# A change to a kernel

A Trainium2 kernel in Tile for eight cores. Each change is traced through the code before it is run; then its result is given, and at the end why.

## The inputs

From the reference program:

~~~python
kernel_name = 'mk_macaron_d1_jaxref_r8_ae5849'
~~~

The reference program's inputs, by name, type and shape, before any split over the cores:

~~~text
L0_attn_x: bfloat16 [1, 2048, 128]
L0_attn_Wqkv: bfloat16 [128, 384]
L0_attn_Wproj: bfloat16 [128, 128]
L0_ffn_Wqkv: bfloat16 [6, 128, 3072]
L0_ffn_q_scale: bfloat16 [6, 64]
L0_ffn_k_scale: bfloat16 [6, 64]
L0_ffn_Wo: bfloat16 [6, 1024, 128]
L0_ffn_ln_g: bfloat16 [6, 128]
L0_ffn_ln_b: bfloat16 [6, 128]
L0_ffn_W1: bfloat16 [6, 128, 682]
L0_ffn_b1: bfloat16 [6, 682]
L0_ffn_W2: bfloat16 [6, 341, 128]
L0_ffn_b2: bfloat16 [6, 128]
~~~

## The kernel

This version passes the check below. Parts that the changes do not touch are left out, as marked.

~~~python
import numpy as np
import ml_dtypes
import concourse.bass as bass
import concourse.tile as tile
from concourse import mybir
F32 = mybir.dt.float32
BF = mybir.dt.bfloat16
OP = mybir.AluOpType
AF = mybir.ActivationFunctionType
AX = mybir.AxisListType.X
DEPTH = 6
HALF = 341
NEG = -30000.0
SAFE = float(np.exp(40.0))
SHARD = ("core_a", "core_b", "hbm")
def input_shard_spec():
    return {
        "L0_attn_x": (None, SHARD, None),
        "L0_ffn_Wo": (None, SHARD, None),
    }
def _constants():
    p = np.arange(128)
# ... lines 23 to 30 left out
        for hf in range(2):
# ... lines 32 to 40 left out
    kk = p % 64
    mt = np.where((kk[:, None] >= i[None]) & (kk[:, None] <= i[None] + 32), 0.0, NEG)
    masks["maskt"] = mt
    ls = np.zeros((128, 32))
    ls[:64, :] = 1
    ls[:64, 1] = 0
    ls[64:, 1] = 1
    c["sums"] = ls
    sub = np.zeros((128, 4, 128))
    for j in range(4):
# ... lines 51 to 63 left out
    for r in range(8):
        tt = 256 * r + np.arange(256)
        fr = tt[None, :] * inv_freq[:, None]
        z = base[:, None] ** ((tt[None, :] - 1024) / 16.0)
        four = np.stack([np.cos(fr) * z, np.sin(fr) * z, np.cos(fr) / z, np.sin(fr) / z], 1)
        percore[r, :, :1024] = np.tile(four.reshape(32, 1024), (4, 1))
        full = np.zeros((128, 512))
        for g in range(2):
            for ch in range(2):
                for_s = masks["masks"].copy()
                for_t = masks["maskt"].copy()
                if r == 0 and ch == 0:
                    for_s[:32, :32] = NEG
                full[:, (2 * g + ch) * 64 : (2 * g + ch) * 64 + 64] = for_s
                for t2 in range(2):
                    m = for_t.copy()
                    if r == 0 and ch == 0 and t2 == 0:
                        m[:32] = NEG
                    o = 256 + 128 * t2 + (2 * g + ch) * 32
# ... lines 83 to 85 left out
    y = np.arange(3968) - 1920
    caus = np.where(y[None, :] <= p[:, None], 0.0, NEG)
    xx = np.arange(3968) - 1920
    caust = np.where(p[:, None] <= xx[None, :], 0.0, NEG)
    return const, offs, percore, caus.astype(ml_dtypes.bfloat16), caust.astype(ml_dtypes.bfloat16)
def kernel(tc, ins, outs):
# ... lines 92 to 102 left out
    with contextlib.ExitStack() as es:
        ec = es.enter_context
        cst = ec(tc.sbuf_pool(name="cst", bufs=1))
        fes = contextlib.ExitStack()
        def open_pools(n):
            return (
                fes.enter_context(tc.sbuf_pool(name=f"wk{n}", bufs=2)),
                fes.enter_context(tc.sbuf_pool(name=f"wkk{n}", bufs=4)),
                fes.enter_context(tc.psum_pool(name=f"ps{n}", bufs=4)),
                fes.enter_context(tc.psum_pool(name=f"pss{n}", bufs=2)),
            )
        wk, wk3, ps, ps2 = open_pools(0)
        ET = mybir.EngineType
        ENG = {ET.PE, ET.Activation, ET.DVE, ET.Pool}
        fes.enter_context(tc.manual_schedule(engines=ENG))
        V, S, G, T = nc.vector, nc.scalar, nc.gpsimd, nc.tensor
        def load_x():
            x0n = wk.tile([128, 2, 128], BF, name="x0n", tag="io", bufs=3)
            nc.sync.dma_start(out=x0n[:], in_=x_in.rearrange("o (t p) c -> p (o t) c", p=128))
            return x0n
        x0n = load_x()
        const = cst.tile(list(const_np.shape), BF, name="const")
        nc.sync.dma_start(out=const[:], in_=d_const[:, :])
        def C(name, n=None):
            a, b = offs[name]
            v = const[:, a:b]
            return v if n is None else v.rearrange("p (n m) -> p n m", n=n)
        core = cst.tile([128, 1536], BF, name="core")
        nc.sync.dma_start(out=core[:], in_=d_core[bass.ds(pid * 128, 128), :])
# ... lines 132 to 134 left out
        qrow = cst.tile([12, 64], BF, name="qrow")
        nc.scalar.dma_start(out=qrow[0:6, :], in_=ins["L0_ffn_q_scale"][:, :])
        nc.scalar.dma_start(out=qrow[6:12, :], in_=ins["L0_ffn_k_scale"][:, :])
        lnrow = cst.tile([12, 128], BF, name="lnrow")
        nc.scalar.dma_start(out=lnrow[0:6, :], in_=ins["L0_ffn_ln_g"][:, :])
        nc.scalar.dma_start(out=lnrow[6:12, :], in_=ins["L0_ffn_ln_b"][:, :])
        b2row = cst.tile([DEPTH, 128], BF, name="b2row")
        nc.scalar.dma_start(out=b2row[:], in_=ins["L0_ffn_b2"][:, :])
        b1r = cst.tile([DEPTH, 2, 342], BF, name="b1r")
        nc.gpsimd.memset(b1r[:], 0.0)
        nc.scalar.dma_start(out=b1r[:, :, 0:HALF], in_=ins["L0_ffn_b1"].rearrange("l (n h) -> l n h", n=2))
        wvwo = wk.tile([128, 2176], BF, name="wvwo", tag="wqkraw", bufs=2)
# ... lines 147 to 151 left out
        for l in range(DEPTH):
            a = wk.tile([128, 2176], BF, name="wqkraw", bufs=2)
            nc.sync.dma_start(out=a[:, 0:2048], in_=Wqkv[l, :, 0:2048])
            wqkraw.append(a)
            wqk.append(cst.tile([128, 2, 4, 2, 4, 32], BF, name=f"wqk{l}"))
            b = cst.tile([128, 2, 342], BF, name=f"w1p{l}")
# ... lines 158 to 160 left out
            d = cst.tile([114, 3, 128], BF, name=f"w2_{l}")
# ... lines 162 to 164 left out
        wattn = cst.tile([128, 384], BF, name="wattn")
        nc.sync.dma_start(out=wattn[:], in_=ins["L0_attn_Wqkv"][:, :])
        wproj = cst.tile([128, 128], BF, name="wproj")
        nc.sync.dma_start(out=wproj[:], in_=ins["L0_attn_Wproj"][:, :])
        eps = cst.tile([128, 1], F32, name="eps")
        G.memset(eps[:], 1e-5)
        tiny = cst.tile([128, 1], F32, name="tiny")
        G.memset(tiny[:], 1e-30)
        ones_bf = C("ones")
        NL = 2 * DEPTH
        rx = [cst.tile([128, 9, 34], BF, name=f"rx{i}") for i in range(DEPTH)] * 2
        rk = [cst.tile([128, 9, 2, 128], BF, name=f"rk{i}") for i in range(DEPTH)] * 2
        rf = [cst.tile([128, 9, 2], BF, name=f"rf{i}") for i in range(DEPTH)] * 2
# ... lines 178 to 181 left out
        wvo = cst.tile([128, 8, DEPTH, 2, 128], BF, name="wvo")
        xg = cst.tile([128, 8, 256], BF, name="xg")
        xgn = cst.tile([128, 8, 2, 128], BF, name="xgn")
        og = cst.tile([128, 8, 2, 128], BF, name="og")
        xs1 = [cst.tile([128, 290], BF, name=f"xs1_{i}") for i in range(2)]
        xs2 = [cst.tile([128, 258], BF, name=f"xs2_{i}") for i in range(2)]
# ... lines 188 to 192 left out
        flg = cst.tile([128, 8], BF, name="flg")
        shared.append(flg)
        def open_collective():
            cc = fes.enter_context(tc.collective(replica_groups=[list(range(8))], shared_outs=[t[:] for t in shared], sems=nsem))
            return cc, iter(cc.sems)
        cc, sem_iter = open_collective()
        good = cst.tile([128, 1], mybir.dt.int32, name="good")
        okay = cst.tile([128, 256], BF, name="okay")
        G.memset(okay[:], 1.0)
        def bcast(dst_ap, dst_tile, src, pat="R p f -> S p R f"):
            sem = next(sem_iter)
            cc.remote_dma_broadcast_einops(dst_ap, src, remote_sem=sem, repeat=pat)
            cc.wait_inc(sem, 16, acquire=[dst_tile[:]])
        tabs = [cst.tile([128, 8, 256], BF, name=f"tab{l}") for l in range(DEPTH)]
        lnc = cst.tile([128, 12], F32, name="lnc")
        lnbm = cst.tile([128, DEPTH, DEPTH], BF, name="lnbm")
        qsc = cst.tile([128, 2, 12], F32, name="qsc")
        x_stack = [cst.tile([128, 128], F32, name=f"xst{c}") for c in range(2)]
        x_res = [cst.tile([128, 128], F32, name=f"xrs{c}") for c in range(2)]
        gq = cst.tile([128, 128], BF, name="gq")
        wvp = cst.tile([128, 128], BF, name="wvp")
        def run(fast):
            x0 = x0n if fast else load_x()
            def prep_values():
                wvt = wk3.tile([128, DEPTH, 128], BF, name="wvt", tag="ysb")
                for q in range(2):
                    tp = ps.tile([128, 512], BF, name="tp", tag="sm")
# ... lines 220 to 222 left out
                for q in range(2):
                    pv = ps2.tile([128, 2, 512], F32, name="pv", tag="ss")
                    mine = wk3.tile([128, 3, 2, 128], BF, name="mine", tag="ysb")
# ... lines 226 to 231 left out
            def prep_small():
                tq = ps.tile([128, 512], BF, name="tq", tag="sm")
                T.transpose(tq[0:64, 0:12], qrow[:], ident[0:12, 0:12])
                T.transpose(tq[:, 16:28], lnrow[:], ident[0:12, 0:12])
                qst = cst.tile([64, 12], BF, name="qst")
# ... lines 237 to 241 left out
                qrep = ps.tile([128, 512], F32, name="qrep", tag="sm")
                sel4 = cst.tile([64, 2, 4, 32], BF, name="sel4")
# ... lines 244 to 250 left out
            def prep_weights(l):
                e = V if l == 0 else G
                raw = wqkraw[l][:, 0:2048].rearrange("c (q g r p f) -> c q g r p f", q=2, g=4, r=4, p=2)
                for qk in range(2):
                    for p_ in range(2):
                        e.tensor_copy(wqk[l][:, qk, :, p_, :, :], raw[:, qk, :, :, p_, :])
            def prep_layer(l):
                e = V if l == 0 else G
                t = tabs[l]
                for qk in range(2):
                    for p_ in range(2):
                        sc = qsc[:, p_, 6 * qk + l : 6 * qk + l + 1]
                        for j in range(2):
                            f = (8.0 if qk == 0 else 1.0) * (-1.0 if j == 1 and p_ == 1 else 1.0)
                            e.tensor_scalar(t[:, 4 * j + 2 * qk + p_, :], btab[:, 2 * qk + j, :], sc, f, OP.mult, OP.mult)
            def prep_bias():
                bp = ps2.tile([128, 2, 512], F32, name="bp", tag="ss")
                for l in range(DEPTH):
                    for n in range(2):
                        T.matmul(bp[0:DEPTH, n, 0:342], lhsT=lnbm[:, l, :], rhs=w1p[l][:, n, :], start=(l == 0), stop=(l == DEPTH - 1))
                V.tensor_tensor(b1r[:], bp[0:DEPTH, :, 0:342], b1r[:], OP.add)
            def prep_mid():
                wt = ps.tile([128, 512], BF, name="wt", tag="sm")
                for j in range(3):
                    T.transpose(wt[:, 128 * j : 128 * j + 128], wattn[:, 128 * j : 128 * j + 128], ident)
                wts = cst.tile([128, 384], BF, name="wts")
                V.tensor_copy(wts[:], wt[:, 0:384])
                gp = ps.tile([128, 512], F32, name="gp", tag="sm")
                T.matmul(gp[:, 0:128], lhsT=wts[:, 0:128], rhs=wts[:, 128:256], start=True, stop=True)
                T.matmul(gp[:, 128:256], lhsT=wts[:, 256:384], rhs=wproj[:], start=True, stop=True)
                V.tensor_scalar(gq[:], gp[:, 0:128], 128.0**-0.5, None, OP.mult)
                V.tensor_copy(wvp[:], gp[:, 128:256])
            def onehot(l):
                return ident[0:DEPTH, l : l + 1].broadcast_to([DEPTH, 128])
            def warm(dst):
                T.matmul(dst, lhsT=ident, rhs=mask, start=True, stop=True, skip_group_check=True)
            def layernorm(src_bf, dst, n=128, gain=None):
                xc = ps.tile([128, 512], F32, name="xc", tag="sm")
                T.matmul(xc[:, 0:n], lhsT=C("center"), rhs=src_bf, start=True, stop=True)
                sq = wk.tile([128, 128], BF, name="lnsq")
                S.activation(sq[:, 0:n], xc[:, 0:n], AF.Square)
                T.matmul(xc[:, 256 : 256 + n], lhsT=C("mean"), rhs=sq[:, 0:n], start=True, stop=True)
                lnv = wk.tile([128, 128], F32, name="lnv")
                S.activation(lnv[:, 0:n], xc[:, 256 : 256 + n], AF.Ln, bias=eps[:, 0:1])
                rstd = wk.tile([128, 128], F32, name="rstd")
                S.activation(rstd[:, 0:n], lnv[:, 0:n], AF.Exp, scale=-0.5)
                if gain is None:
                    V.tensor_tensor(dst, xc[:, 0:n], rstd[:, 0:n], OP.mult)
                else:
                    V.scalar_tensor_tensor(dst, xc[:, 0:n], gain, rstd[:, 0:n], OP.mult, OP.mult)
            def write_shift(dst, x, off, c):
                o = off + 128 * c
                V.tensor_copy(dst[0:64, o : o + 128], x[0:64, :])
                S.activation(dst[64:128, o + 1 : o + 129], x[64:128, :], AF.Copy)
            S.preload_act_table_set("natural_log_exp_and_others")
            def send_x(i):
                bcast(rx[i][:, 1:9, 0:33], rx[i], xs1[i % 2][:, 256:289])
            late = []
            def attention(i, l, xs, prep):
                tab = tabs[l]
                W = wqk[l]
                xsn = wk.tile([128, 2, 2, 128], BF, name="xsn")
                qkt, ysbs = {}, {}
                def halo_x():
                    V.tensor_copy(xs[64:128, 32:33], rx[i][64:128, bass.ds(pid, 1), 32:33].rearrange("p a t -> p (a t)"))
                    V.tensor_copy(xs[:, 0:32], rx[i][:, bass.ds(pid, 1), 0:32].rearrange("p a t -> p (a t)"))
                def values():
                    for c in (1, 0):
                        xt = ps.tile([128, 512], BF, name="xt", tag="sm")
                        for t in range(2):
                            T.transpose(xt[:, 128 * t : 128 * t + 128], xs[:, 128 * c + 32 * t : 128 * c + 32 * t + 128], ident)
                        S.activation(xsn[:, c, :, :].rearrange("p t f -> p (t f)"), xt[:, 0:256], AF.Copy, scale=-1.0 if fast else 1.0)
                sbs, rbss, sss, pns = {}, {}, {}, {}
                pqs, sqs, n2s, rots = {}, {}, {}, {}
                def project(g):
                    sb = wk.tile([128, 2, 2, 256], BF, name="sb", bufs=3)
                    sbs[g] = sb
                    pqs[g] = [ps.tile([128, 512], F32, name="pq", tag="sm") for _ in range(2)]
                    for c in (1, 0):
                        for qk in range(2):
                            for p_ in range(2):
                                o = p_ * 256 + 128 * c
                                T.matmul(
                                    pqs[g][qk][:, o : o + 128], lhsT=W[:, qk, g, p_, :, :].rearrange("c r f -> c (r f)"),
                                    rhs=xs[:, 32 + 128 * c : 160 + 128 * c], start=True, stop=True,
                                )
                def evacuate(g):
                    for qk in range(2):
                        (V.tensor_copy if g == 0 else S.copy)(sbs[g][:, qk, :, :].rearrange("p a t -> p (a t)"), pqs[g][qk][:])
                def square(g):
                    sqs[g] = wk.tile([128, 2, 2, 256], BF, name="sq", tag="t", bufs=5)
                    for qk in range(2):
                        S.activation(sqs[g][:, qk, :, :].rearrange("p a t -> p (a t)"), pqs[g][qk][:], AF.Square)
                def norms(g):
                    if g % 2 == 0:
                        n2s[g // 2] = ps2.tile([128, 2, 512], F32, name="n2", tag="ss")
                    n2 = n2s[g // 2][:, g % 2, :].rearrange("p (q t) -> p q t", q=2)
                    for p_ in range(2):
                        T.matmul(n2, lhsT=C("headsum"), rhs=sqs[g][:, :, p_, :], start=(p_ == 0), stop=(p_ == 1))
                def invnorm(g):
                    n2 = n2s[g // 2][:, g % 2, :].rearrange("p (q t) -> p q t", q=2)
                    rbs = wk.tile([128, 2, 256], BF, name="rbs")
                    rbss[g] = rbs
                    ln2 = wk.tile([128, 2, 256], F32, name="ln2", bufs=1)
                    S.activation(ln2[:], n2, AF.Ln, bias=tiny[:, 0:1])
                    S.activation(rbs[:], ln2[:], AF.Exp, scale=-0.5)
                    tail(g)
                def spin(g):
                    us = []
                    for j in range(2):
                        u_ = wk.tile([128, 2, 2, 256], BF, name=f"u{j}", tag="t", bufs=5)
                        V.tensor_tensor(u_[:].rearrange("p q a t -> p (q a t)"), sbs[g][:].rearrange("p q a t -> p (q a t)"), tab[:, 4 * j : 4 * j + 4, :].rearrange("p n t -> p (n t)"), OP.mult)
                        us.append(u_)
                    V.tensor_tensor(us[0][:], us[0][:], us[1][:, :, ::-1, :], OP.add)
                    rots[g] = us[0]
                def place(g):
                    u = g // 2
                    if g % 2 == 0:
                        qkt[u] = wk.tile([128, 2, 2, 2, 288], BF, name="qkt")
                    rbc = wk.tile([128, 2, 256], BF, name="rbc")
                    V.tensor_scalar(rbc[:], rbss[g][:], 1e12, None, OP.min)
                    V.tensor_tensor(qkt[u][:, g % 2, :, :, 32:288], rots[g][:], rbc[:].unsqueeze(2).broadcast_to([128, 2, 2, 256]), OP.mult)
                ksends = {}
                def tail(g):
                    u = g // 2
                    if g % 2 == 0:
                        ksends[u] = wk.tile([128, 2, 2, 32], BF, name="ksend")
                    kt = sbs[g][:, 1, :, 224:256]
                    t0 = wk.tile([128, 2, 32], BF, name="t0", bufs=1)
                    t1 = wk.tile([128, 2, 32], BF, name="t1", bufs=1)
                    G.tensor_tensor(t0[:], kt, tab[:, 2:4, 224:256], OP.mult)
                    G.tensor_tensor(t1[:], kt, tab[:, 6:8, 224:256], OP.mult)
                    kn = wk.tile([128, 2, 32], BF, name="kn", bufs=1)
                    G.tensor_tensor(kn[:], t0[:], t1[:, ::-1, :], OP.add)
                    rt = wk.tile([128, 32], BF, name="rt", bufs=1)
                    G.tensor_scalar(rt[:], rbss[g][:, 1, 224:256], 1e12, None, OP.min)
                    G.tensor_tensor(ksends[u][:, g % 2, :, :], kn[:], rt[:].unsqueeze(1).broadcast_to([128, 2, 32]), OP.mult)
                    if g % 2 == 1:
                        bcast(rk[i][:, 1:9, u, :], rk[i], ksends[u][:].rearrange("p g a t -> p (g a t)"))
                def halo_k(u):
                    G.tensor_copy(
                        qkt[u][:, :, 1, :, 0:32],
                        rk[i][:, bass.ds(pid, 1), u, :].rearrange("p o (g a t) -> p (o g) a t", g=2, a=2),
                    )
                def scores(u, rr):
                    ss = ps2.tile([128, 2, 512], F32, name="ss")
                    sss[u, rr] = ss
                    m0 = 256 if fast else 0
                    for b in range(2):
                        T.matmul(ss[:, b, m0:512], lhsT=ident, rhs=mask[:, m0:512], start=True, stop=False, skip_group_check=True)
                    for kind in (1,) if fast else (0, 1):
                        for c in (1, 0):
                            for g in range(2):
                                for a in range(2):
                                    for w in (3, 2, 1, 0):
                                        for b in range(2):
                                            r = 2 * rr + b
                                            rows = slice(32 * r, 32 * r + 32)
                                            t0 = 128 * c + 32 * w
                                            q_ = qkt[u][rows, g, 0, a, 32 + t0 : 64 + t0]
                                            k_ = qkt[u][rows, g, 1, a, t0 : t0 + 64]
                                            t, hf = w % 2, w // 2
                                            if kind == 0:
                                                o = 64 * (2 * g + c)
                                                T.matmul(
                                                    ss[32 * w : 32 * w + 32, b, o : o + 64], lhsT=q_, rhs=k_,
                                                    start=False, stop=False, tile_position=(32 * r, 32 * w), skip_group_check=True,
                                                )
                                            else:
                                                o = 256 + 128 * t + 32 * (2 * g + c)
                                                T.matmul(
                                                    ss[64 * hf : 64 * hf + 64, b, o : o + 32], lhsT=k_, rhs=q_,
                                                    start=False, stop=fast, tile_position=(32 * r, 64 * hf), skip_group_check=True,
                                                )
                pes, lnls, lps, rls, rlu = {}, {}, {}, {}, {}
                def rowmax(u, rr):
                    ss = sss[u, rr]
                    nm = wk.tile([128, 8], BF, name="nm")
                    V.tensor_reduce(nm[:].rearrange("p (b n) -> p b n", b=2), ss[:, :, 0:256].rearrange("p b (n k) -> p b n k", n=4), AX, OP.max, negate=True)
                    dm = wk.tile([128, 8, 32], BF, name="dm", bufs=1)
                    (G if u == 0 else V).tensor_tensor(dm[:], C("i32").unsqueeze(1).broadcast_to([128, 8, 32]), nm[:].unsqueeze(2).broadcast_to([128, 8, 32]), OP.mult)
                    for b in range(2):
                        for t in range(2):
                            o = 256 + 128 * t
                            T.matmul(ss[:, b, o : o + 128], lhsT=C("lsel", 2)[:, t, :], rhs=dm[:, 4 * b : 4 * b + 4, :].rearrange("p n i -> p (n i)"), start=False, stop=False, skip_group_check=True)
                    pe = wk.tile([128, 2, 256], BF, name="pe")
                    pes[u, rr] = pe
                    S.activation(pe[:], ss[:, :, 256:512], AF.Exp)
                def sums(u, rr):
                    ss, pe = sss[u, rr], pes[u, rr]
                    lp = ps.tile([128, 512], F32, name="lp", tag="sm")
                    for j in range(4):
                        b, t = j // 2, j % 2
                        T.matmul(lp[32 * j : 32 * j + 32, 0:128], lhsT=C("sums"), rhs=pe[:, b, 128 * t : 128 * t + 128], start=True, stop=True, tile_position=(0, 32 * j))
                    lnl = wk.tile([128, 128], BF, name="lnl")
                    lnls[u, rr] = lnl
                    S.activation(lnl[:], lp[:, 0:128], AF.Ln)
                def divide(u, rr):
                    ss, lnl = sss[u, rr], lnls[u, rr]
                    for j in range(4):
                        b, t = j // 2, j % 2
                        o = 256 + 128 * t
                        T.matmul(ss[:, b, o : o + 128], lhsT=C("sub", 4)[:, j, :], rhs=lnl[:], start=False, stop=True, skip_group_check=True)
                    pn = wk.tile([128, 2, 2, 2, 2, 32], BF, name="pn")
                    pns[u, rr] = pn
                    S.activation(pn[:].rearrange("p b t g c n -> p b (t g c n)"), ss[:, :, 256:512], AF.Exp)
                def softmax(u, rr):
                    ss = sss[u, rr]
                    pe = wk.tile([128, 2, 256], BF, name="pe")
                    pes[u, rr] = pe
                    S.activation(pe[:], ss[:, :, 256:512], AF.Exp)
                    lp = ps.tile([128, 512], F32, name="lp", tag="sm")
                    lps[u, rr] = lp
                    for j in range(4):
                        b, t = j // 2, j % 2
                        T.matmul(lp[32 * j : 32 * j + 32, 0:128], lhsT=C("sums"), rhs=pe[:, b, 128 * t : 128 * t + 128], start=True, stop=True, tile_position=(0, 32 * j))
                def invert(u, rr):
                    lp = lps[u, rr]
                    if rr == 0:
                        rlu[u] = wk.tile([128, 2, 128], BF, name="rl", bufs=1)
                    rl = rlu[u][:, rr, :]
                    if u == 0:
                        lnl = wk.tile([128, 128], F32, name="lnf", bufs=1)
                        S.activation(lnl[:], lp[:, 0:128], AF.Ln)
                        S.activation(rl, lnl[:], AF.Exp, scale=-1.0)
                    else:
                        with nc.allow_low_precision(reason="bf16 reciprocal row sums"):
                            V.reciprocal(rl, lp[:, 0:128])
                    if u == 0 and rr == 1:
                        check(rlu[u][:].rearrange("p r n -> p (r n)"))
                    rb = ps.tile([128, 512], F32, name="rb", tag="sm")
                    rls[u, rr] = rb
                    for j in range(4):
                        T.matmul(rb[:, 128 * j : 128 * j + 128], lhsT=C("sub", 4)[:, j, :], rhs=rl, start=True, stop=True, skip_group_check=True)
                def scale(u, rr):
                    pn = wk.tile([128, 2, 2, 2, 2, 32], BF, name="pn")
                    pns[u, rr] = pn
                    V.tensor_tensor(pn[:].rearrange("p b t g c n -> p (b t g c n)"), pes[u, rr][:].rearrange("p b n -> p (b n)"), rls[u, rr][:], OP.mult)
                def weigh(u, rr):
                    pn = pns[u, rr]
                    ysb = wk3.tile([128, 2, 512], BF, name="ysb")
                    ysbs[u, rr] = ysb
                    for hf in range(2):
                        y = ps.tile([128, 512], F32, name="y", tag="sm")
                        for c in range(2):
                            for t in range(2):
                                o = (2 * c + t) * 128
                                T.matmul(
                                    y[:, o : o + 128].rearrange("p (b g n) -> p b g n", b=2, g=2),
                                    lhsT=xsn[64 * hf : 64 * hf + 64, c, t, :],
                                    rhs=pn[64 * hf : 64 * hf + 64, :, t, :, c, :],
                                    start=True, stop=True,
                                )
                        (S.copy if hf == 0 or (fast and u == 0) else V.tensor_copy)(ysb[:, hf, :], y[:])
                acc = []
                def project_out(u, rr):
                    first, last = (u, rr) == (0, 0), (u, rr) == (1, 1)
                    if first:
                        acc.append(ps.tile([128, 512], F32, name="po", tag="sm"))
                    po = acc[0]
                    for b in range(2):
                        for g in range(2):
                            h = 4 * (2 * u + g) + 2 * rr + b
                            T.matmul(
                                po[:, 0:256].rearrange("p (w i) -> p w i", w=8),
                                lhsT=wvo[:, h // 2, l, h % 2, :],
                                rhs=ysbs[u, rr][:].rearrange("p f (ct k i) -> p (f ct) k i", ct=4, k=4)[:, :, 2 * b + g, :],
                                start=first and b == 0 and g == 0, stop=last and b == 1 and g == 1,
                            )
                def finish():
                    po = acc[0]
                    pov = po[:, 0:256].rearrange("p (f c n) -> p f c n", f=2, c=2)
                    for c in (1, 0):
                        xv = x_stack[c][:].rearrange("p (f n) -> p f n", f=2)
                        V.tensor_tensor(xv, pov[:, :, c, :], xv, OP.add)
                        write_shift(xs2[i % 2], x_stack[c], 0, c)
                        if c == 1:
                            bcast(rf[i][:, 1:9, 0:1], rf[i], xs2[i % 2][:, 256:257])
                halo_x()
                project(0)
                project(1)
                square(0)
                evacuate(0)
                evacuate(1)
                if fast and i == 0:
                    prep_layer(0)
                norms(0)
                square(1)
                spin(0)
                project(2)
                invnorm(0)
                norms(1)
                spin(1)
                evacuate(2)
                square(2)
                place(0)
                project(3)
                invnorm(1)
                norms(2)
                place(1)
                evacuate(3)
                square(3)
                spin(2)
                values()
                invnorm(2)
                prep()
                halo_k(0)
                scores(0, 0)
                norms(3)
                place(2)
                invnorm(3)
                scores(0, 1)
                spin(3)
                place(3)
                if fast:
                    softmax(0, 0)
                    softmax(0, 1)
                    halo_k(1)
                    invert(0, 0)
                    invert(0, 1)
                    scores(1, 0)
                    scores(1, 1)
                    scale(0, 0)
                    weigh(0, 0)
                    scale(0, 1)
                    weigh(0, 1)
                    softmax(1, 0)
                    project_out(0, 0)
                    softmax(1, 1)
                    invert(1, 0)
                    project_out(0, 1)
                    invert(1, 1)
                    scale(1, 0)
                    weigh(1, 0)
                    scale(1, 1)
                    weigh(1, 1)
                    project_out(1, 0)
                    project_out(1, 1)
                    finish()
                    late.append(lambda: check(rlu[1][:].rearrange("p r n -> p (r n)")))
                    return
                rowmax(0, 0)
                rowmax(0, 1)
                sums(0, 0)
                sums(0, 1)
                divide(0, 0)
                divide(0, 1)
                halo_k(1)
                weigh(0, 0)
                scores(1, 0)
                weigh(0, 1)
                scores(1, 1)
                project_out(0, 0)
                rowmax(1, 0)
                rowmax(1, 1)
                project_out(0, 1)
                sums(1, 0)
                sums(1, 1)
                divide(1, 0)
                divide(1, 1)
                weigh(1, 0)
                weigh(1, 1)
                project_out(1, 0)
                project_out(1, 1)
                finish()
            def ffn(i, l, last):
                xs = xs2[i % 2]
                gate, xns, hps = {}, {}, {}
                for c in (1, 0):
                    if c == 0:
                        V.tensor_copy(xs[64:128, 0:1], rf[i][64:128, bass.ds(pid, 1), 0:1].rearrange("p a t -> p (a t)"))
                    xn = wk.tile([128, 128], BF, name="xn")
                    layernorm(xs[:, 128 * c : 128 * c + 128], xn[:], gain=lnc[:, l : l + 1])
                    xns[c] = xn
                    hps[c] = ps2.tile([128, 2, 512], F32, name="hp", tag="ss")
                    for n in (1, 0):
                        for j in range(3):
                            T.matmul(hps[c][0:114, n, 128 * j : 128 * j + 128], lhsT=b1r[:, n, 114 * j : 114 * j + 114], rhs=onehot(l), start=(j == 0), stop=False, skip_group_check=True)
                for c in (1, 0):
                    for n in (1, 0):
                        for j in range(3):
                            T.matmul(hps[c][0:114, n, 128 * j : 128 * j + 128], lhsT=w1p[l][:, n, 114 * j : 114 * j + 114], rhs=xns[c][:], start=False, stop=True, skip_group_check=True)
                while late:
                    late.pop()()
                for c in (1, 0):
                    gate[c] = wk.tile([114, 384], BF, name="gl")
# ... lines 637 to 640 left out
                for c in (1, 0):
                    hhs[c] = wk.tile([114, 3, 128], BF, name="hh")
                    V.tensor_tensor(hhs[c][:].rearrange("p j t -> p (j t)"), hps[c][0:114, 0, 0:384], gate[c][:], OP.mult)
                    po = ps.tile([128, 512], F32, name="pf", tag="sm")
                    pos[c] = po
                    T.matmul(po[:, 0:128], lhsT=b2row[:], rhs=onehot(l), start=True, stop=False)
                    for j in range(3):
                        n = 114 if j < 2 else 113
                        T.matmul(po[:, 0:128], lhsT=w2[l][0:n, j, :], rhs=hhs[c][0:n, j, :], start=False, stop=(j == 2))
                for c in (1, 0):
                    V.tensor_tensor(x_stack[c][:], pos[c][:, 0:128], x_stack[c][:], OP.add)
                    if not last:
                        write_shift(xs1[(i + 1) % 2], x_stack[c], 32, c)
                        if c == 1:
                            send_x(i + 1)
            def check(rl):
                clip = wk.tile([128, 256], BF, name="clip", bufs=1)
                G.tensor_scalar(clip[:], rl, 1.0 / SAFE, SAFE, OP.max, OP.min)
                G.tensor_tensor(clip[:], clip[:], rl, OP.subtract)
                G.tensor_scalar(clip[:], clip[:], 0.0, None, OP.is_equal)
                G.tensor_tensor(okay[:], okay[:], clip[:], OP.mult)
            def ln_plain(dst, c):
                xb = wk.tile([128, 128], BF, name="xb")
                V.tensor_copy(xb[:], x_res[c][:])
                layernorm(xb[:], dst)
            def stack(s):
# ... lines 667 to 675 left out
                for l in range(DEPTH):
                    i = s * DEPTH + l
                    def prep():
                        if fast and s == 0 and l == 0:
                            prep_values()
                            prep_bias()
                        if fast and s == 0 and l == 2:
                            prep_mid()
                        if fast and s == 0 and l + 1 < DEPTH:
                            prep_weights(l + 1)
                            prep_layer(l + 1)
# ... lines 687 to 690 left out
                    if fast and i == NL - 1:
                        mine = wk.tile([128, 1], BF, name="mine")
# ... lines 693 to 695 left out
                    if fast and i == NL - 1:
                        fp = ps.tile([128, 512], F32, name="fp", tag="sm")
                        T.matmul(fp[:, 0:8], lhsT=ones_bf, rhs=flg[:], start=True, stop=True)
                        count = wk.tile([128, 1], F32, name="count")
# ... lines 700 to 703 left out
            xt0 = ps.tile([128, 512], BF, name="xt0", tag="sm")
# ... lines 705 to 709 left out
            if not fast:
                caus = wk.tile([128, 2176], BF, name="caus", tag="wqkraw", bufs=2)
                nc.sync.dma_start(out=caus[:], in_=d_caus[:, bass.ds(1792 - pid * 256, 2176)])
            caust = wk.tile([128, 2176], BF, name="caust", tag="wqkraw", bufs=2)
            nc.sync.dma_start(out=caust[:], in_=d_caust[:, bass.ds(pid * 256, 2176)])
            xh = wk.tile([128, 256], BF, name="xh", tag="io", bufs=3)
# ... lines 716 to 718 left out
            tp = ps.tile([128, 512], BF, name="tpm", tag="sm")
            for c in range(2):
                T.transpose(tp[:, 128 * c : 128 * c + 128], xh[:, 128 * c : 128 * c + 128], ident)
            xhn = wk.tile([128, 256], BF, name="xhn", tag="io", bufs=3)
            V.tensor_copy(xhn[:], tp[:, 0:256])
            bcast(xgn[:].rearrange("p r a b -> p r (a b)"), xgn, xhn[:])
            qp = ps.tile([128, 512], F32, name="qp", tag="sm")
            T.matmul(qp[:, 0:256], lhsT=gq[:], rhs=xh[:], start=True, stop=True)
            qm = wk.tile([128, 256], BF, name="qm", tag="io", bufs=3)
# ... lines 728 to 730 left out
            for t in () if fast else range(2):
                mx = wk.tile([128, 2], F32, name="mx")
                for j in range(2):
                    sp = ps2.tile([128, 2, 512], F32, name="sp", tag="ss")
# ... lines 735 to 739 left out
                nmx = wk.tile([128, 1], F32, name="nmx")
                V.tensor_reduce(nmx[:], mx[:], AX, OP.max, negate=True)
                dm = wk.tile([128, 128], BF, name="dmm")
                V.tensor_scalar(dm[:], ident, nmx[:, 0:1], None, OP.mult)
                dms.append(dm)
            acc = ps.tile([128, 512], F32, name="acc", tag="sm")
            lacc = ps.tile([128, 512], F32, name="lacc", tag="sm")
            pms = {}
            def mid_scores(kq):
                st = ps2.tile([128, 2, 512], F32, name="st", tag="ss")
                for j in range(4):
                    kt = 4 * kq + j
                    dst = st[:, j // 2, 256 * (j % 2) : 256 * (j % 2) + 256]
                    o = 1920 - 128 * kt
                    T.matmul(dst, lhsT=ident, rhs=caust[:, o : o + 256], start=True, stop=False, skip_group_check=True)
                    T.matmul(dst, lhsT=xgf[:, 128 * kt : 128 * kt + 128], rhs=qm[:], start=False, stop=fast, skip_group_check=True)
                    for t in () if fast else range(2):
                        T.matmul(dst[:, 128 * t : 128 * t + 128], lhsT=ones_bf, rhs=dms[t][:], start=False, stop=True, skip_group_check=True)
                pms[kq] = wk3.tile([128, 4, 256], BF, name="pm", tag="ysb")
                S.activation(pms[kq][:].rearrange("p k q -> p (k q)"), st[:].rearrange("p b q -> p (b q)"), AF.Exp)
            def mid_weigh(kq):
                for j in range(4):
                    kt = 4 * kq + j
                    T.matmul(acc[:, 0:256], lhsT=xgn[:, kt // 2, kt % 2, :], rhs=pms[kq][:, j, :], start=(kt == 0), stop=(kt == 15))
                    T.matmul(lacc[:, 0:256], lhsT=ones_bf, rhs=pms[kq][:, j, :], start=(kt == 0), stop=(kt == 15))
# ... lines 765 to 769 left out
            lnrl = wk.tile([128, 2, 256], BF, name="lnrl", tag="ln2", bufs=1)
# ... lines 771 to 774 left out
            ym = wk.tile([128, 256], BF, name="ym", tag="io", bufs=3)
            V.tensor_tensor(ym[:], acc[:, 0:256], lnrl[:, 1, :], OP.mult)
            om = ps.tile([128, 512], F32, name="om", tag="sm")
# ... lines 778 to 781 left out
            xo = wk.tile([128, 256], BF, name="xo", tag="io", bufs=3)
            for c in (1, 0):
                V.tensor_copy(xo[:, 128 * c : 128 * c + 128], x_res[c][:])
            to = ps.tile([128, 512], BF, name="to", tag="sm")
            for c in range(2):
                T.transpose(to[:, 128 * c : 128 * c + 128], xo[:, 128 * c : 128 * c + 128], ident)
            xon = wk.tile([128, 256], BF, name="xon", tag="io", bufs=3)
# ... lines 789 to 804 left out
~~~

## The check

Each version is built for the chip and then run in the instruction-level simulator with its race detector on. The run must end, and the outputs must be finite and agree with the reference within bounds. A version can fail by a data race, a semaphore race, a deadlock, NaN or inf, wrong values, a read of memory that it has not written, or a refusal by the build. The simulator fills memory that was never written with NaN and refuses most reads of bytes that still belong to an earlier tile. Tile gives a tile its slot at its first write; tiles of one tag take their slots in the order in which the code first writes them, while other ready work may be reordered; a deadlock over slots is found when the kernel is built.

## Change 1, to the kernel above

~~~diff
--- before.py
+++ after.py
@@ -107,7 +107,7 @@
         def open_pools(n):
             return (
                 fes.enter_context(tc.sbuf_pool(name=f"wk{n}", bufs=2)),
-                fes.enter_context(tc.sbuf_pool(name=f"wkk{n}", bufs=4)),
+                fes.enter_context(tc.sbuf_pool(name=f"wkk{n}", bufs=3)),
                 fes.enter_context(tc.psum_pool(name=f"ps{n}", bufs=4)),
                 fes.enter_context(tc.psum_pool(name=f"pss{n}", bufs=2)),
             )
@@ -321,7 +321,7 @@
                             T.transpose(xt[:, 128 * t : 128 * t + 128], xs[:, 128 * c + 32 * t : 128 * c + 32 * t + 128], ident)
                         S.activation(xsn[:, c, :, :].rearrange("p t f -> p (t f)"), xt[:, 0:256], AF.Copy, scale=-1.0 if fast else 1.0)
                 sbs, rbss, sss, pns = {}, {}, {}, {}
-                pqs, sqs, n2s, rots = {}, {}, {}, {}
+                pqs, sqs, n2s, rots, tails = {}, {}, {}, {}, []
                 def project(g):
                     sb = wk.tile([128, 2, 2, 256], BF, name="sb", bufs=3)
                     sbs[g] = sb
@@ -354,7 +354,6 @@
                     ln2 = wk.tile([128, 2, 256], F32, name="ln2", bufs=1)
                     S.activation(ln2[:], n2, AF.Ln, bias=tiny[:, 0:1])
                     S.activation(rbs[:], ln2[:], AF.Exp, scale=-0.5)
-                    tail(g)
                 def spin(g):
                     us = []
                     for j in range(2):
@@ -370,23 +369,39 @@
                     rbc = wk.tile([128, 2, 256], BF, name="rbc")
                     V.tensor_scalar(rbc[:], rbss[g][:], 1e12, None, OP.min)
                     V.tensor_tensor(qkt[u][:, g % 2, :, :, 32:288], rots[g][:], rbc[:].unsqueeze(2).broadcast_to([128, 2, 2, 256]), OP.mult)
-                ksends = {}
-                def tail(g):
-                    u = g // 2
-                    if g % 2 == 0:
-                        ksends[u] = wk.tile([128, 2, 2, 32], BF, name="ksend")
-                    kt = sbs[g][:, 1, :, 224:256]
-                    t0 = wk.tile([128, 2, 32], BF, name="t0", bufs=1)
-                    t1 = wk.tile([128, 2, 32], BF, name="t1", bufs=1)
-                    G.tensor_tensor(t0[:], kt, tab[:, 2:4, 224:256], OP.mult)
-                    G.tensor_tensor(t1[:], kt, tab[:, 6:8, 224:256], OP.mult)
-                    kn = wk.tile([128, 2, 32], BF, name="kn", bufs=1)
-                    G.tensor_tensor(kn[:], t0[:], t1[:, ::-1, :], OP.add)
-                    rt = wk.tile([128, 32], BF, name="rt", bufs=1)
-                    G.tensor_scalar(rt[:], rbss[g][:, 1, 224:256], 1e12, None, OP.min)
-                    G.tensor_tensor(ksends[u][:, g % 2, :, :], kn[:], rt[:].unsqueeze(1).broadcast_to([128, 2, 32]), OP.mult)
-                    if g % 2 == 1:
-                        bcast(rk[i][:, 1:9, u, :], rk[i], ksends[u][:].rearrange("p g a t -> p (g a t)"))
+                def tail_project():
+                    kp = ps.tile([128, 512], F32, name="kp", tag="sm")
+                    for g in range(4):
+                        for p_ in range(2):
+                            o = 64 * g + 32 * p_
+                            T.matmul(
+                                kp[:, o : o + 32], lhsT=W[:, 1, g, p_, :, :].rearrange("c r f -> c (r f)"),
+                                rhs=xs[:, 256:288], start=True, stop=True, skip_group_check=True,
+                            )
+                    kt = wk.tile([128, 4, 2, 32], BF, name="kt", bufs=1)
+                    ksq = wk.tile([128, 4, 2, 32], BF, name="ksq", bufs=1)
+                    S.activation(ksq[:].rearrange("p g a t -> p (g a t)"), kp[:, 0:256], AF.Square)
+                    V.tensor_copy(kt[:].rearrange("p g a t -> p (g a t)"), kp[:, 0:256])
+                    tails.extend((kp, ksq, kt))
+                def tail_send():
+                    kp, ksq, kt = tails
+                    t1 = wk.tile([128, 4, 2, 32], BF, name="t1", bufs=1)
+                    kn = wk.tile([128, 4, 2, 32], BF, name="kn", bufs=1)
+                    tb = [tab[:, n : n + 2, 224:256].unsqueeze(1).broadcast_to([128, 4, 2, 32]) for n in (2, 6)]
+                    G.tensor_tensor(kn[:], kt[:], tb[0], OP.mult)
+                    G.tensor_tensor(t1[:], kt[:], tb[1], OP.mult)
+                    G.tensor_tensor(kn[:], kn[:], t1[:, :, ::-1, :], OP.add)
+                    n2 = kp[:, 256:384].rearrange("p (g t) -> p g t", g=4)
+                    for p_ in range(2):
+                        T.matmul(n2, lhsT=C("headsum"), rhs=ksq[:, :, p_, :], start=(p_ == 0), stop=(p_ == 1), skip_group_check=True)
+                    kln = wk.tile([128, 4, 32], F32, name="kln", tag="lnv", bufs=2)
+                    S.activation(kln[:], n2, AF.Ln, bias=tiny[:, 0:1])
+                    rt = wk.tile([128, 4, 32], BF, name="rt", bufs=1)
+                    S.activation(rt[:], kln[:], AF.Exp, scale=-0.5)
+                    G.tensor_scalar(rt[:], rt[:], 1e12, None, OP.min)
+                    ksend = wk.tile([128, 4, 2, 32], BF, name="ksend")
+                    G.tensor_tensor(ksend[:], kn[:], rt[:].unsqueeze(2).broadcast_to([128, 4, 2, 32]), OP.mult)
+                    bcast(rk[i][:, 1:9, :, :].rearrange("p r u n -> p r (u n)"), rk[i], ksend[:].rearrange("p g a t -> p (g a t)"))
                 def halo_k(u):
                     G.tensor_copy(
                         qkt[u][:, :, 1, :, 0:32],
@@ -425,9 +440,9 @@
                 pes, lnls, lps, rls, rlu = {}, {}, {}, {}, {}
                 def rowmax(u, rr):
                     ss = sss[u, rr]
-                    nm = wk.tile([128, 8], BF, name="nm")
+                    nm = wk.tile([128, 8], BF, name="nm", bufs=1)
                     V.tensor_reduce(nm[:].rearrange("p (b n) -> p b n", b=2), ss[:, :, 0:256].rearrange("p b (n k) -> p b n k", n=4), AX, OP.max, negate=True)
-                    dm = wk.tile([128, 8, 32], BF, name="dm", bufs=1)
+                    dm = wk.tile([128, 8, 32], BF, name="dm", tag="clip", bufs=1)
                     (G if u == 0 else V).tensor_tensor(dm[:], C("i32").unsqueeze(1).broadcast_to([128, 8, 32]), nm[:].unsqueeze(2).broadcast_to([128, 8, 32]), OP.mult)
                     for b in range(2):
                         for t in range(2):
@@ -469,13 +484,9 @@
                     if rr == 0:
                         rlu[u] = wk.tile([128, 2, 128], BF, name="rl", bufs=1)
                     rl = rlu[u][:, rr, :]
-                    if u == 0:
-                        lnl = wk.tile([128, 128], F32, name="lnf", bufs=1)
-                        S.activation(lnl[:], lp[:, 0:128], AF.Ln)
-                        S.activation(rl, lnl[:], AF.Exp, scale=-1.0)
-                    else:
-                        with nc.allow_low_precision(reason="bf16 reciprocal row sums"):
-                            V.reciprocal(rl, lp[:, 0:128])
+                    lnl = wk.tile([128, 128], F32, name="lnf", bufs=1)
+                    S.activation(lnl[:], lp[:, 0:128], AF.Ln)
+                    S.activation(rl, lnl[:], AF.Exp, scale=-1.0)
                     if u == 0 and rr == 1:
                         check(rlu[u][:].rearrange("p r n -> p (r n)"))
                     rb = ps.tile([128, 512], F32, name="rb", tag="sm")
@@ -501,7 +512,7 @@
                                     rhs=pn[64 * hf : 64 * hf + 64, :, t, :, c, :],
                                     start=True, stop=True,
                                 )
-                        (S.copy if hf == 0 or (fast and u == 0) else V.tensor_copy)(ysb[:, hf, :], y[:])
+                        (S.copy if hf == 0 else V.tensor_copy)(ysb[:, hf, :], y[:])
                 acc = []
                 def project_out(u, rr):
                     first, last = (u, rr) == (0, 0), (u, rr) == (1, 1)
@@ -526,14 +537,16 @@
                         write_shift(xs2[i % 2], x_stack[c], 0, c)
                         if c == 1:
                             bcast(rf[i][:, 1:9, 0:1], rf[i], xs2[i % 2][:, 256:257])
+                tail_project()
                 halo_x()
                 project(0)
-                project(1)
                 square(0)
                 evacuate(0)
-                evacuate(1)
                 if fast and i == 0:
                     prep_layer(0)
+                tail_send()
+                project(1)
+                evacuate(1)
                 norms(0)
                 square(1)
                 spin(0)
@@ -548,41 +561,41 @@
                 invnorm(1)
                 norms(2)
                 place(1)
+                halo_k(0)
                 evacuate(3)
                 square(3)
                 spin(2)
+                invnorm(2)
+                norms(3)
+                spin(3)
+                invnorm(3)
+                place(2)
                 values()
-                invnorm(2)
                 prep()
-                halo_k(0)
                 scores(0, 0)
-                norms(3)
-                place(2)
-                invnorm(3)
                 scores(0, 1)
-                spin(3)
                 place(3)
+                halo_k(1)
                 if fast:
                     softmax(0, 0)
                     softmax(0, 1)
-                    halo_k(1)
+                    scores(1, 0)
                     invert(0, 0)
                     invert(0, 1)
-                    scores(1, 0)
                     scores(1, 1)
                     scale(0, 0)
+                    scale(0, 1)
+                    softmax(1, 0)
+                    softmax(1, 1)
                     weigh(0, 0)
-                    scale(0, 1)
+                    invert(1, 0)
                     weigh(0, 1)
-                    softmax(1, 0)
-                    project_out(0, 0)
-                    softmax(1, 1)
-                    invert(1, 0)
-                    project_out(0, 1)
                     invert(1, 1)
                     scale(1, 0)
+                    project_out(0, 0)
+                    scale(1, 1)
                     weigh(1, 0)
-                    scale(1, 1)
+                    project_out(0, 1)
                     weigh(1, 1)
                     project_out(1, 0)
                     project_out(1, 1)
@@ -595,7 +608,6 @@
                 sums(0, 1)
                 divide(0, 0)
                 divide(0, 1)
-                halo_k(1)
                 weigh(0, 0)
                 scores(1, 0)
                 weigh(0, 1)
~~~

### Trace

1. Hunks in order.
 - `wkk` pool: bufs 4 to 3; its tag is `ysb` (`ysb`, `wvt`, `mine`, `pm`).
 - `tails` list added per attention call.
 - `invnorm` loses `tail(g)`.
 - Old `tail` becomes `tail_project` (PSUM `kp` on tag `sm`; `kt`, `ksq`) and `tail_send` (`t1`, `kn`, `kln` on tag `lnv`, `rt`, `ksend`, one `bcast` into `rk[i]` in place of two).
 - `rowmax`: `nm` bufs 1; `dm` moves to tag `clip`.
 - `invert`: Ln/Exp for both u.
 - `weigh`: evacuation engine for hf 1.
 - Call order: tail first, `halo_k`, `norms(3)`, `spin(3)`, `place`, `values` and the fast softmax chain reordered; `halo_k(1)` earlier on the slow path.

2. Does `xs[:, 256:288]` hold the old tail tokens? The old tail used `sbs[g][:, 1, :, 224:256]`, and `project` maps token t to column 32+t, so tokens 224..255 are columns 256..287. `write_shift(..., 32, 1)` has o=160: partitions 0-63 get columns 160..287, partitions 64-127 get 161..288. All are written before the layer. `halo_x` writes only 0..31, plus 32 on the upper half, so reading before it loses nothing. The first layer's writer is in `stack`, partly left out; `send_x` already reads columns 256..288 of that buffer.

3. Values and layout. `kp` column 64g+32p_ matches `kt` [4,2,32]. The tables are `tab[2:4]` and `tab[6:8]`, as before, with `t1[:, :, ::-1, :]` swapping p_. `n2` sums `ksq[:, :, 0, :]` and `ksq[:, :, 1, :]` through `headsum`, as `norms` does; Exp(-0.5 Ln) and the 1e12 clamp are kept. The sent row is index 64g+32a+t; with u=g//2 that is 128u+64(g%2)+32a+t, exactly what `halo_k` unpacks by `(g a t)`. The destination `p r (u n)` is [128,8,256], the shape `xgn` already uses. The contents agree.

4. Is `tab` ready at `tail_send` for i=0? `prep_layer(0)` precedes `tail_send()`. The later layers of the first fast stack get theirs from `prep()` one layer earlier. `W` is read by `tail_project` just before `project(0)`, with only `halo_x` between, which writes no weights.

5. PSUM inside `kp`: eight single matmuls with `start=True` share one bank. By the Trainium skill's PSUM page, `first_mm` clears bits, not data, so columns 0..255 survive. The `n2` group at 256..383 starts once and accumulates once, with no other matmul in that bank between. `S.activation(ksq...)` and `V.tensor_copy(kt...)` both read the bank, and the later matmuls write it; could they collide? All are accesses to one tile, and Tile serializes two engines on one bank of one tensor. `square(0)`/`evacuate(0)` have the same two-engine read on `pq`.

6. Operand legality. The Pool operations touch `kt`, `kn`, `t1`, `tab`, `rt`, `ksend`, all SBUF. Their patterns are at most three free dims: broadcast table [4 step 0, 2, 32], reversed [4,2,32], `rt` [4, 2 step 0, 32]. PSUM is read only by ACT and DVE. The in-place `kn` addition reads and writes the same partitions.

7. Tag `sm`, 4 slots. `kp` takes one, `project(0)` two, `project(1)` needs two. By then `square(0)` and `evacuate(0)` free the first pair, and the Ln in `tail_send` frees `kp`; all come earlier in code. `project(2)` and `project(3)` come after the squares and evacuations of groups 0 and 1. `values` needs two slots; groups 2 and 3 are evacuated by then.

8. Fast chain on `sm`. lp00, lp01, rb00, rb01 fill 4, with lp00 and lp01 freed by the Ln in `invert`. `scale(0,0)` and `scale(0,1)` free the rb pair. lp10 and lp11 take two, and `weigh(0,0)` uses two and frees them. `invert(1,0)` frees lp10 and takes rb10. At `weigh(0,1)` rb10 and lp11 are live plus two `y`: exactly 4. Would a strict rotation hand `y` the slot of lp11, released only in `invert(1,1)`? Slots come from a free pool; the old chain held `po` across more than four later `sm` tiles and could not build under rotation. The two slots of `weigh(0,0)` are free, so no cycle. Then rb11 follows the Ln of lp11, `po` follows `scale(1,0)`, and `weigh(1,0)` has `po` plus two.

9. Tag `ss`, 2 slots. `n2[0]` ends at `invnorm(1)`, `n2[1]` at `invnorm(3)`, both now before `prep()` and `scores(0,0)`, so `pv` and `bp` find more room. `scores(1,0)` follows `softmax(0,0)`, whose Exp is the last reader of ss00; `scores(1,1)` follows `softmax(0,1)`.

10. SBUF tags in the new order.
 - `t` (5): u0 of group 2 lives past `spin(3)`; at `spin(3)` only that tile plus two new ones are needed, as `sq` 3 ended at `norms(3)`.
 - `rbs` (2): rbs2 and rbs3 together are exactly 2, after `place(1)`.
 - `sb` (3): sb3 follows `spin(0)`.
 - `pe` (2): pe10 after `scale(0,0)`, pe11 after `scale(0,1)`.
 - `pn` (2): pn10 and pn11 follow both `weigh(0,*)`.
 - `rl` (1): u=1's first write comes after u=0's matmuls and `check`. The late check of u=1 is popped in `ffn`, before the next layer's `invert`.

11. `ysb` with 3 slots: (0,0), (0,1), then `project_out(0,0)`, (1,0), `project_out(0,1)`, (1,1); three suffice. Slow path: `project_out(0,0)` and `(0,1)` both precede `weigh(1,0)`. `prep_values` shows `wvt` plus two `mine`, three tiles; its inner lines are left out. `pm` is driven by left-out lines, so its order is not guessed.

12. `clip`: `dm` is 256 BF, the same 512 bytes; writes and reads are finished per `rowmax`. `nm` with one buffer is read by `dm` before the next reduce. `kln` is 512 bytes, as `lnv`.

13. SBUF bytes per partition. Removed: ksend 512, t0/t1/kn 384, rt 64, one nm on the slow path (16, or 32 padded), one `wkk` slot 2048. Added: kt, ksq, t1, kn 2048, rt 256, ksend 1024. That is 3328 added against 3008 removed on the fast path and 3040 on the slow, so the total grows by about 300 bytes. PSUM stays 4×1 + 2×2 = 8 banks.

14. Communication. Each rank takes one fewer semaphore per layer, all in the same order; the `nsem` lines are left out, but demand only falls. `cc.wait_inc(sem, 16, acquire=[dst_tile[:]])` covers the whole `rk[i]`, and both `halo_k` calls come after it. `halo_k(0)` follows `place(0)`, which creates `qkt[0]`; `halo_k(1)` follows `place(2)`, which creates `qkt[1]`; both precede their scores. Can a peer's earlier send at i+6 overwrite `rk[i]` while it is still read? Its xs depends on layer i+5, whose `halo_x` waited on every rank's `send_x(i+5)`, and that depends on each rank's scores of layer i. It cannot.

15. Cross-engine waiting. Pool issues `tail_send` before any `halo_k`; ACT's Ln waits on PE, PE on `project(0)`, and that on `halo_x`, fed by the previous layer's `send_x`. No later local work is needed, and the peers follow the same order.

16. Forecast: no fault is found in the printed lines. The riskiest new accesses are the single broadcast into `rk[i]` and the tight four slots at `weigh(0,1)`. The first is closed by the whole-tile `acquire`, the second by `weigh(0,0)`'s own evacuation. What remains open is unseen slot use of `ysb` and semaphore bookkeeping. A pass is expected.

Verdict before the run: it passes the check (chance of passing: 86 in 100).

### Result

The version passed the check.

## Why change 1 passed

A near version read memory that it had not written, or went out of bounds:

~~~text
concourse.bass_interp.WorkerFailure: Worker process crashed during simulation: 1 (exit code 1), 3 (exit code 1), 4 (exit code 1), 5 (exit code 1), 7 (exit code 1)
Worker 1 raised RuntimeError: Attempt to read data for sbuf tensor tab0_259 (id: 71) accessed memory that's uninitialized
(The other workers' errors are in this exception's `raised`, and on stderr.)
~~~

From that version to this one:

~~~diff
--- before.py
+++ after.py
@@ -383,4 +383,7 @@
                     S.activation(ksq[:].rearrange("p g a t -> p (g a t)"), kp[:, 0:256], AF.Square)
                     V.tensor_copy(kt[:].rearrange("p g a t -> p (g a t)"), kp[:, 0:256])
+                    tails.extend((kp, ksq, kt))
+                def tail_send():
+                    kp, ksq, kt = tails
                     t1 = wk.tile([128, 4, 2, 32], BF, name="t1", bufs=1)
                     kn = wk.tile([128, 4, 2, 32], BF, name="kn", bufs=1)
@@ -389,7 +392,4 @@
                     G.tensor_tensor(t1[:], kt[:], tb[1], OP.mult)
                     G.tensor_tensor(kn[:], kn[:], t1[:, :, ::-1, :], OP.add)
-                    tails.extend((kp, ksq, kn))
-                def tail_send():
-                    kp, ksq, kn = tails
                     n2 = kp[:, 256:384].rearrange("p (g t) -> p g t", g=4)
                     for p_ in range(2):
@@ -543,9 +543,9 @@
                 square(0)
                 evacuate(0)
+                if fast and i == 0:
+                    prep_layer(0)
                 tail_send()
                 project(1)
                 evacuate(1)
-                if fast and i == 0:
-                    prep_layer(0)
                 norms(0)
                 square(1)
~~~

The place most likely to break was the table read of the moved tail. In the first fast layer `tab` is `tabs[0]`, first written by `prep_layer(0)`; `tail_send` reads it through `tb`, that is `tab[:, n : n + 2, 224:256]`. Two things keep the order here: the reads stand in `tail_send`, not in `tail_project`, and `if fast and i == 0:` / `prep_layer(0)` stands above `tail_send()`. For the later layers of the first fast stack, `prep_layer(l + 1)` runs in the previous layer's `prep()`; the second stack reads the same `tabs`.

The near version had the `t1` and `kn` products inside `tail_project`, the first call of the layer, and `prep_layer(0)` only after `evacuate(1)`. Pool then read `tab0` before any write. The message names this: "Attempt to read data for sbuf tensor tab0_259" of "uninitialized" memory. Tile orders a read only behind a write already traced, so the later `prep_layer(0)` could not supply the values. With the split alone, and `prep_layer(0)` left below `tail_send()`, the same read would likely fail (not run). The deciding rule, that never-written memory must as a rule not be read, comes from the check and the message. Before the change, `tail(0)` ran inside `invnorm(0)`, after `prep_layer(0)`.

On a chip. No chip run of this version is shown, and a pass in the simulator leaves that open.

The trace in hindsight. Step 4 decided it: it asked whether `tab` is ready at `tail_send` for i=0 and closed it with `prep_layer(0)`, the very line the near version lacks there. The recount agrees: 8 PSUM banks, four `sm` slots at `weigh(0,1)`, columns 256..287 for the tail. Step 16 named the broadcast and those slots as riskiest rather than the table read. Steps 2, 11 and 14 touched left-out lines: the first writer in `stack`, the insides of `prep_values`, and `nsem`. The pass settles these doubts for the simulator only.

To carry over. When a computation is moved to the front of a layer, list every operand it reads, tables included, and check for the first layer that each one's writer stands earlier in the code.
